# A change to a kernel

A Trainium2 kernel in raw Bass. Each change is traced through the code before it is run; then its result is given, and at the end why.

## The inputs

From the reference program:

~~~python
kernel_name = 'mk_macaron_d1_jaxref_r8_d90e26'
~~~

The reference program's inputs, by name, type and shape:

~~~text
L0_attn_resid_stream: float32 [4, 512, 128]
L0_attn_attn_mask: int32 [2, 256]
L0_attn_W_q: float32 [16, 128, 64]
L0_attn_W_k: float32 [16, 128, 64]
L0_attn_W_v: float32 [16, 128, 64]
L0_attn_W_o: float32 [16, 64, 128]
L0_attn_b_q: float32 [16, 64]
L0_attn_b_k: float32 [16, 64]
L0_attn_b_v: float32 [16, 64]
L0_attn_b_o: float32 [128]
L0_attn_ln_w: float32 [128]
L0_attn_ln_b: float32 [128]
L0_ffn_ln_g: float32 [128]
L0_ffn_ln_b: float32 [128]
L0_ffn_attn_w: float32 [128, 128]
L0_ffn_attn_b: float32 [128]
L0_ffn_gate_w: float32 [128, 8]
L0_ffn_w1: float32 [8, 128, 512]
L0_ffn_b1: float32 [8, 512]
L0_ffn_w2: float32 [8, 512, 128]
L0_ffn_b2: float32 [8, 128]
L0_ffn_next_w: float32 [128, 128]
L0_ffn_next_b: float32 [128]
~~~

## The kernel

This version passes the check below.

~~~python
from contextlib import ExitStack
import concourse.bass as bass
from concourse import mybir
ALU = mybir.AluOpType
ACT = mybir.ActivationFunctionType
F32 = mybir.dt.float32
F32R = mybir.dt.float32r
P = 128
EPS = 1e-5
NEG = -1e30
BIG = 3e38
def macaron_kernel(nc, resid, W_q, W_k, W_v, W_o, b_q, b_k, b_v, b_o, aln_w, aln_b,
                   ln_g, ln_b, attn_w, attn_b, w1, b1, w2, b2, next_w, next_b, out):
    B, S, D = resid.shape
    H, _, DH = W_q.shape
    E, _, DFF = w1.shape
    NT = B * S // P
    TB = S // P
    FC = DFF // P
    NP = H // 2
    MB = NT // E
    G = B * NP
    SCALE = DH ** -0.5
    CPP = 2 * TB
    assert D == P and 2 * DH == P and S == 512 and MB == 2 and TB == 4 and NP == 8
    PT_CHUNKS = [[(0, 0)], [(1, 0), (3, 384)], [(2, 0)]]
    PT_WIDTH = [512, 512, 256]
    PT_AT = [0, 512, 1024]
    PT_OF_KEY = {0: 0, 1: 512, 3: 896, 2: 1024}
    Q_AT = [0, 128, 384, 768]
    HW = 1280
    NW = 4
    C_LNG, C_LNB, C_ATTNB, C_NEXTB, C_ALNW, C_ALNB = range(6)
    C_B2 = 6
    C_B1 = C_B2 + E
    C_BQ = C_B1 + E * FC
    C_BK = C_BQ + NP
    NCONST = C_BK + NP
    PEELED = 5
    PAIRS_OF_SEQUENCES = ((0, 2), (1, 3))
    def misc(b, p, what):
        if isinstance(b, int) and b == 0 and p < 2:
            return 4 + 4 * p + ("k", "q", "v", "x").index(what)
        if p < 2:
            return b * 26 + (4 + 3 * p + ("k", "q", "v", "out").index(what))
        if p == 2:
            return b * 26 + (11 + ("out", "k", "q", "v").index(what))
        return b * 26 + (15 + 3 * (p - 3) + ("k", "q", "v").index(what))
    LAST_OUT = misc(B - 1, 6, "v")
    NORMS = [(b, which) for pair in PAIRS_OF_SEQUENCES for which in (0, 1) for b in pair]
    NORMS += [(0, 0), (2, 0), (0, 1), (2, 1), (1, 0), (1, 1), (3, 0), (3, 1)]
    LOOP_NORMS = len(NORMS)
    def norms_up_to(phase, b, which):
        if phase < 2:
            return NORMS.index((b, which), 8 * phase) + 1
        return LOOP_NORMS + 2 * b + which + 1
    with ExitStack() as ctx:
        def sb(name, shape, dt=F32):
            return ctx.enter_context(nc.sbuf_tensor(name, shape, dt))
        def sem(name):
            return ctx.enter_context(nc.semaphore(name))
        banks = [ctx.enter_context(nc.psum_tensor(f"bank{i}", [P, 512], F32)) for i in range(8)]
        ident = sb("ident", [P, P])
        mask = sb("mask", [P, S])
        const_rows = sb("const_rows", [NCONST, P])
        consts = sb("consts", [P, NCONST])
        half_pow = sb("half_pow", [P, TB])
        bv_row = sb("bv_row", [P, H * DH])
        bo_row = sb("bo_row", [P, D])
        wproj_hi = sb("wproj_hi", [P, 3, H * DH], F32R)
        wproj_lo = sb("wproj_lo", [P, 3, H * DH], F32R)
        wo = sb("wo", [P, NP, D])
        wattn = sb("wattn", [P, D])
        wnext = sb("wnext", [P, D])
        w1_sb = sb("w1_sb", [P, NW, DFF])
        w2_sb = sb("w2_sb", [P, NW, FC, D])
        x_res = sb("x_res", [P, NT, D])
        x_norm = sb("x_norm", [P, NT, D])
        x_norm2 = sb("x_norm2", [P, NT, D])
        stats = sb("stats", [P, 2, TB, 6])
        st_sum, st_diff, st_m2, st_mean, st_diff2, st_var4, st_var, st_rstd = (
            sb(f"st_{name}", [P, 2, TB]) for name in ("sum", "diff", "m2", "mean", "diff2", "var4", "var", "rstd"))
        xT = sb("xT", [P, B, S])
        x0T = sb("x0T", [P, B, S])
        xT_hi = sb("xT_hi", [P, B, S], F32R)
        xT_lo = sb("xT_lo", [P, B, S], F32R)
        xcur_hi = sb("xcur_hi", [P, S], F32R)
        xcur_lo = sb("xcur_lo", [P, S], F32R)
        oT = sb("oT", [P, 2, S])
        q_hi = sb("q_hi", [P, 2, S], F32R)
        q_lo = sb("q_lo", [P, 2, S], F32R)
        k_hi = sb("k_hi", [P, 2, S], F32R)
        k_lo = sb("k_lo", [P, 2, S], F32R)
        v_sb = sb("v_sb", [P, TB, H * DH])
        prob = sb("prob", [P, 2, 2, HW])
        probT = sb("probT", [P, 2, 2, HW])
        wproj = probT[:].rearrange("p a b c -> p (a b c)")[:, 0:3 * H * DH].rearrange("p (i c) -> p i c", i=3)
        hT = prob[:].rearrange("p a b c -> p (a b c)")[:, 0:2 * FC * MB * P].rearrange("p (a c t) -> p a c t", a=2, c=FC)
        yT = x_norm[:].rearrange("p (b t) d -> p b (t d)", b=B)
        neg_max = sb("neg_max", [P, 2, CPP])
        row_sum = sb("row_sum", [P, 2, CPP])
        row_rec = sb("row_rec", [P, 2, CPP])
        zT = sb("zT", [P, NP, S])
        x_in = sem("x_in")
        rows_in = sem("rows_in")
        bv_in = sem("bv_in")
        bo_in = sem("bo_in")
        bo_added = sem("bo_added")
        wproj_in = sem("wproj_in")
        wo_in = sem("wo_in")
        wdense_in = sem("wdense_in")
        expert_in = [sem(f"expert_in{i}") for i in range(NW)]
        pool_init = sem("pool_init")
        ident_ready = sem("ident_ready")
        mask_ready = sem("mask_ready")
        wsplit_hi = sem("wsplit_hi")
        wsplit_ready = sem("wsplit_ready")
        consts_T = sem("consts_T")
        consts_ready = sem("consts_ready")
        stats_done = sem("stats_done")
        norm_math = sem("norm_math")
        var_ready = sem("var_ready")
        rstd_ready = sem("rstd_ready")
        normed = sem("normed")
        nT_full = sem("nT_full")
        x0T_full = sem("x0T_full")
        nT_ready = sem("nT_ready")
        x0T_ready = sem("x0T_ready")
        attn_full = sem("attn_full")
        xattn_ready = sem("xattn_ready")
        h_full = sem("h_full")
        h_ready = sem("h_ready")
        y_full = sem("y_full")
        y_ready = sem("y_ready")
        next_full = sem("next_full")
        o_ready = sem("o_ready")
        oback_full = sem("oback_full")
        resid_done = sem("resid_done")
        out_done = sem("out_done")
        xin_full = sem("xin_full")
        xin_ready = sem("xin_ready")
        xhi_ready = sem("xhi_ready")
        xlo_ready = sem("xlo_ready")
        xcur_in = sem("xcur_in")
        misc_full = sem("misc_full")
        misc_free = sem("misc_free")
        qk_hi_ready = sem("qk_hi_ready")
        s_full = sem("s_full")
        s_masked = sem("s_masked")
        exp_done = sem("exp_done")
        rec_ready = sem("rec_ready")
        prob_ready = sem("prob_ready")
        pt_full = [sem("pt_full0"), sem("pt_full1")]
        pt_evac = [sem("pt_evac0"), sem("pt_evac1")]
        pv_done = sem("pv_done")
        z_ready = sem("z_ready")
        MISC = banks[0]
        SCORE = banks[1:5]
        PT = banks[5:7]
        ZT = banks[7]
        X0_BANK = [banks[1], banks[3]]
        N_BANK = [banks[2], banks[4]]
        H_BANK = [banks[5:7], (banks[0], banks[7])]
        Y_BANK = [banks[1], banks[2]]
        O_BANK = [banks[0], banks[7]]
        x_dram = resid.rearrange("b (t p) d -> p (b t) d", p=P)
        out_dram = out.rearrange("b (t p) d -> p (b t) d", p=P)
        def walk(eng, step):
            for p in range(PEELED):
                step(0, p)
            with eng.Fori(0, B - 1) as b:
                for p in range(PEELED, NP):
                    step(b, p)
                for p in range(PEELED):
                    step(b + 1, p)
            for p in range(PEELED, NP):
                step(B - 1, p)
        def first(b, p, n):
            return isinstance(b, int) and b * NP + p < n
        def last(b, p):
            return isinstance(b, int) and b == B - 1 and p == NP - 1
        def last_b(b):
            return isinstance(b, int) and b == B - 1
        def before(b, p, n):
            return (b, p - n) if p >= n else (b - 1, p - n + NP)
        block = ctx.enter_context(nc.Block())
        @block.sync
        def _(sp):
            for b in (0, 2, 1, 3):
                sp.dma_start(x_res[:, b * TB:(b + 1) * TB, :], x_dram[:, b * TB:(b + 1) * TB, :]).then_inc(x_in, 16)
            row = lambda v: v.rearrange("(a d) -> a d", d=P)
            for at, src in ((C_LNG, row(ln_g)), (C_LNB, row(ln_b)), (C_ATTNB, row(attn_b)), (C_NEXTB, row(next_b)),
                            (C_ALNW, row(aln_w)), (C_ALNB, row(aln_b)), (C_B2, b2),
                            (C_B1, b1.rearrange("e (c d) -> (e c) d", d=P)),
                            (C_BQ, b_q.rearrange("(j t) e -> j (t e)", t=2)),
                            (C_BK, b_k.rearrange("(j t) e -> j (t e)", t=2))):
                sp.dma_start(const_rows[at:at + src.shape[0], :], src).then_inc(rows_in, 16)
            sp.dma_start(wattn[:], attn_w).then_inc(wdense_in, 16)
            sp.dma_start(wnext[:], next_w).then_inc(wdense_in, 16)
            def load_expert(f, e):
                if f * E + e >= NW:
                    sp.wait_ge(y_full, f * E + e - NW + 1)
                sp.dma_start(w1_sb[:, e % NW, :], w1[e]).then_inc(expert_in[e % NW], 16)
                sp.dma_start(w2_sb[:, e % NW, :, :], w2[e].rearrange("(c p) d -> p c d", p=P)
                             ).then_inc(expert_in[e % NW], 16)
            for e in range(NW):
                load_expert(0, e)
            for i, w in enumerate((W_q, W_k, W_v)):
                sp.dma_start(wproj[:, i, :].rearrange("p (h e) -> p h e", h=H),
                             w.rearrange("h d e -> d h e")).then_inc(wproj_in, 16)
            sp.dma_start(wo[:], W_o.rearrange("(j t) e d -> (t e) j d", t=2)).then_inc(wo_in, 16)
            sp.dma_start(bv_row[:], b_v.rearrange("(a h) e -> a (h e)", a=1).broadcast_to([P, H * DH])
                         ).then_inc(bv_in, 16)
            sp.dma_start(bo_row[:], row(b_o).broadcast_to([P, D])).then_inc(bo_in, 16)
            for e in range(NW, E):
                load_expert(0, e)
            def stage_x(b):
                for dst, src in ((xcur_hi, xT_hi), (xcur_lo, xT_lo)):
                    sp.dma_start(dst[:].bitcast(F32), src[:, bass.ds(b, 1), :].rearrange("p a s -> p (a s)").bitcast(F32)
                                 ).then_inc(xcur_in, 16)
            sp.wait_ge(xhi_ready, 1)
            sp.wait_ge(xlo_ready, 1)
            stage_x(0)
            for e in range(NW):
                load_expert(1, e)
            sp.wait_ge(xlo_ready, B)
            with sp.Fori(1, B) as b:
                sp.wait_ge(misc_free, b * 26 + (misc(0, 5, "v") + 1 - 26))
                stage_x(b)
            for e in range(NW, E):
                load_expert(1, e)
            for n, b in enumerate((0, 2, 1, 3)):
                sp.wait_ge(resid_done, B + n + 1)
                sp.dma_start(out_dram[:, b * TB:(b + 1) * TB, :], x_res[:, b * TB:(b + 1) * TB, :]).then_inc(out_done, 16)
            sp.wait_ge(out_done, 16 * B)
        @block.gpsimd
        def _(pool):
            pool.memset(ident[:], 0.0).then_inc(pool_init, 1)
            pool.memset(mask[:], 0.0).then_inc(pool_init, 1)
            pool.memset(half_pow[:], -0.5).then_inc(pool_init, 1)
            pool.wait_ge(pool_init, 3)
            pool.affine_select(out=ident[:], in_=ident[:], compare_op=ALU.not_equal, fill=1.0, base=0,
                               pattern=[[-1, P]], channel_multiplier=1).then_inc(ident_ready, 1)
            tri = mask[:, S - P:S]
            pool.affine_select(out=tri, in_=tri, compare_op=ALU.is_ge, fill=NEG, base=0,
                               pattern=[[-1, P]], channel_multiplier=1).then_inc(mask_ready, 1)
            def rstd(n, par):
                pool.wait_ge(var_ready, n + 1)
                pool.tensor_tensor(st_rstd[:, par, :], st_var[:, par, :], half_pow[:], ALU.pow).then_inc(rstd_ready, 1)
            for n in range(8):
                rstd(n, n % 2)
            pool.wait_ge(wproj_in, 48)
            for i in range(3):
                pool.tensor_copy(wproj_hi[:, i, :], wproj[:, i, :]).then_inc(wsplit_hi, 1)
            for i in range(3):
                pool.wait_ge(wsplit_hi, i + 1)
                pool.tensor_tensor(wproj_lo[:, i, :], wproj[:, i, :], wproj_hi[:, i, :],
                                   ALU.subtract).then_inc(wsplit_ready, 1)
            for n in range(8, 12):
                rstd(n, n % 2)
            def add_bo(b):
                pool.wait_ge(normed, TB * norms_up_to(1, b, 0))
                for t in range(b * TB, (b + 1) * TB):
                    pool.tensor_tensor(x_res[:, t, :], x_res[:, t, :], bo_row[:], ALU.add).then_inc(bo_added, 1)
            pool.wait_ge(bo_in, 16)
            def divide(g, p, half):
                pool.wait_ge(rec_ready, g * 2 + (half + 1))
                for s in range(4 * half, 4 * half + 4):
                    qi, h = TB - 1 - s // 2, s % 2
                    chunk = prob[:, p % 2, h, Q_AT[qi]:Q_AT[qi] + P * (qi + 1)]
                    pool.tensor_tensor(chunk, chunk, row_rec[:, p % 2, s:s + 1].broadcast_to([P, P * (qi + 1)]),
                                       ALU.mult).then_inc(prob_ready, 1)
            def step(b, p):
                g = b * NP + p
                if not first(b, p, 1):
                    divide(g - 1, p + 1, 1)
                divide(g, p, 0)
                if isinstance(b, int) and b == 0 and p < 2:
                    rstd(12 + 2 * p, 0)
                    rstd(13 + 2 * p, 1)
                    add_bo(2 * p + 1)
                    add_bo(2 * p)
                if p in (2, 3) and not first(b, p, NP):
                    rstd(b * 2 + (LOOP_NORMS - 2 + p - 2), p - 2)
            walk(pool, step)
            divide(G - 1, NP - 1, 1)
            rstd(LOOP_NORMS + 2 * B - 2, 0)
            rstd(LOOP_NORMS + 2 * B - 1, 1)
        @block.scalar
        def _(act):
            def norm_affine(f, k):
                for j, b in enumerate(PAIRS_OF_SEQUENCES[k]):
                    act.wait_ge(nT_full, 4 * f + 2 * k + j + 1)
                    act.activation(xT[:, b, :], N_BANK[j][:], ACT.Identity, scale=consts[:, C_LNG:C_LNG + 1],
                                   bias=consts[:, C_LNB:C_LNB + 1]).then_inc(nT_ready, 1)
            def ffn(f):
                def hidden(e):
                    par = e % 2
                    for c in range(FC):
                        if c % 2 == 0:
                            act.wait_ge(h_full, ((f * E + e) * FC + c) // 2 + 1)
                        act.activation(hT[:, par, c, :], H_BANK[par][c // 2][:, (c % 2) * 256:(c % 2) * 256 + 256],
                                       ACT.Gelu, bias=consts[:, C_B1 + e * FC + c:C_B1 + e * FC + c + 1]
                                       ).then_inc(h_ready, 1)
                def output(e):
                    k, i = e // TB, e % TB
                    act.wait_ge(y_full, f * E + e + 1)
                    act.activation(yT[:, k:k + 3:2, i * P:(i + 1) * P],
                                   Y_BANK[e % 2][:, 0:MB * P].rearrange("p (m t) -> p m t", m=MB), ACT.Identity,
                                   bias=consts[:, C_B2 + e:C_B2 + e + 1]).then_inc(y_ready, 1)
                def experts(k):
                    hidden(TB * k)
                    for e in range(TB * k, TB * k + TB):
                        if e + 1 < TB * k + TB:
                            hidden(e + 1)
                        output(e)
                def last_gelu(k):
                    for j in range(2):
                        n = 4 * f + 2 * k + j
                        act.wait_ge(next_full, n + 1)
                        if n >= 2:
                            act.wait_ge(oback_full, n - 1)
                        act.activation(oT[:, j, :], O_BANK[j][:], ACT.Gelu,
                                       bias=consts[:, C_NEXTB:C_NEXTB + 1]).then_inc(o_ready, 1)
                if f == 0:
                    norm_affine(0, 0)
                experts(0)
                norm_affine(f, 1)
                last_gelu(0)
                experts(1)
                if f == 0:
                    for j, b in enumerate((0, 2)):
                        act.wait_ge(xin_ready, j + 1)
                        high(b)
                last_gelu(1)
            def high(b):
                act.copy(xT_hi[:, b, :], xT[:, b, :]).then_inc(xhi_ready, 1)
            act.wait_ge(consts_T, 1)
            act.copy(consts[:], banks[7][:, 0:NCONST]).then_inc(consts_ready, 1)
            act.wait_ge(consts_ready, 1)
            ffn(0)
            def qk_high(use, hi, par, col):
                act.wait_ge(misc_full, use + 1)
                act.activation(hi[:, par, :], MISC[:], ACT.Identity, bias=consts[:, col:col + 1]).then_inc(qk_hi_ready, 1)
            def exp_chunk(g, p, s):
                qi, h = TB - 1 - s // 2, s % 2
                act.wait_ge(s_masked, g * CPP + s + 1)
                chunk = prob[:, p % 2, h, Q_AT[qi]:Q_AT[qi] + P * (qi + 1)]
                act.activation(chunk, chunk, ACT.Exp, bias=neg_max[:, p % 2, s:s + 1], scale=-1.0,
                               accum_out=row_sum[:, p % 2, s:s + 1]).then_inc(exp_done, 1)
            def evac_pt(b, p, k):
                g = b * NP + p
                act.wait_ge(pt_full[1], g * 3 + k // 2 + 1)
                h, c = k // 3, k % 3
                act.copy(probT[:, p % 2, h, PT_AT[c]:PT_AT[c] + PT_WIDTH[c]], PT[1][:, 0:PT_WIDTH[c]]).then_inc(pt_evac[1], 1)
            def evac_z(b, p):
                act.wait_ge(pv_done, b * NP + p + 1)
                if p == 0 and not first(b, p, NP):
                    act.wait_ge(misc_full, misc(b, 2, "out") + 1)
                act.copy(zT[:, p, :], ZT[:]).then_inc(z_ready, 1)
            def step(b, p):
                g = b * NP + p
                nxt, par = (p + 1) % NP, (p + 1) % 2
                exp_chunk(g, p, 0)
                exp_chunk(g, p, 1)
                if not last(b, p):
                    qk_high(misc(b, p, "k"), k_hi, par, C_BK + nxt)
                exp_chunk(g, p, 2)
                exp_chunk(g, p, 3)
                if not first(b, p, 2):
                    evac_z(*before(b, p, 2))
                if not last(b, p):
                    qk_high(misc(b, p, "q"), q_hi, par, C_BQ + nxt)
                exp_chunk(g, p, 4)
                exp_chunk(g, p, 5)
                if not first(b, p, 1):
                    evac_pt(*before(b, p, 1), 1)
                    evac_pt(*before(b, p, 1), 3)
                exp_chunk(g, p, 6)
                exp_chunk(g, p, 7)
                if not first(b, p, 1):
                    evac_pt(*before(b, p, 1), 5)
                if isinstance(b, int) and b == 0 and p < 2:
                    act.wait_ge(misc_free, misc(0, p, "x") + 1)
                    high(2 * p + 1)
            qk_high(2, k_hi, 0, C_BK)
            qk_high(3, q_hi, 0, C_BQ)
            walk(act, step)
            evac_z(B - 1, NP - 2)
            for k in (1, 3, 5):
                evac_pt(B - 1, NP - 1, k)
            norm_affine(1, 0)
            evac_z(B - 1, NP - 1)
            ffn(1)
        @block.vector
        def _(dve):
            def tile(x, b, t):
                if isinstance(b, int):
                    return x[:, b * TB + t, :]
                return x[:, bass.ds(b * TB + t, 1), :].rearrange("p a d -> p (a d)")
            def norm_stats(n, par, b, src):
                for t in range(TB):
                    dve.bn_stats(stats[:, par, t, :], tile(src, b, t)).then_inc(stats_done, 1)
                dve.wait_ge(stats_done, n * TB + TB)
                mean_e, m2_e, mean_o, m2_o = (stats[:, par, :, k] for k in (1, 2, 4, 5))
                total, diff, m2, mean, diff2, var4, var = (
                    x[:, par, :] for x in (st_sum, st_diff, st_m2, st_mean, st_diff2, st_var4, st_var))
                dve.tensor_tensor(total, mean_e, mean_o, ALU.add).then_inc(norm_math, 1)
                dve.tensor_tensor(diff, mean_e, mean_o, ALU.subtract).then_inc(norm_math, 1)
                dve.tensor_tensor(m2, m2_e, m2_o, ALU.add).then_inc(norm_math, 1)
                dve.wait_ge(norm_math, n * 6 + 2)
                dve.tensor_tensor(diff2, diff, diff, ALU.mult).then_inc(norm_math, 1)
                dve.tensor_scalar(mean, total, 0.5, None, ALU.mult).then_inc(norm_math, 1)
                dve.wait_ge(norm_math, n * 6 + 4)
                dve.scalar_tensor_tensor(var4, m2, 4.0 / D, diff2, ALU.mult, ALU.add).then_inc(norm_math, 1)
                dve.wait_ge(norm_math, n * 6 + 6)
                dve.tensor_scalar(var, var4, 0.25, EPS, ALU.mult, ALU.add).then_inc(var_ready, 1)
            def norm_apply(n, par, b, src, dst):
                dve.wait_ge(rstd_ready, n + 1)
                for t in range(TB):
                    dve.tensor_scalar(tile(dst, b, t), tile(src, b, t), st_mean[:, par, t:t + 1],
                                      st_rstd[:, par, t:t + 1], ALU.subtract, ALU.mult).then_inc(normed, 1)
            def norm_pair(n, pair):
                for j in range(2):
                    norm_stats(n + j, j, pair[j], x_res)
                for j in range(2):
                    norm_apply(n + j, j, pair[j], x_res, x_norm)
                    dve.wait_ge(normed, TB * (n + j + 1))
                    norm_stats(n + 2 + j, j, pair[j], x_norm)
                for j in range(2):
                    norm_apply(n + 2 + j, j, pair[j], x_norm, x_norm2)
            def front(f, k):
                for j, b in enumerate(PAIRS_OF_SEQUENCES[k]):
                    dve.wait_ge(x0T_full, 4 * f + 2 * k + j + 1)
                    dve.tensor_scalar(x0T[:, b, :], X0_BANK[j][:], consts[:, C_ATTNB:C_ATTNB + 1], None,
                                      ALU.add).then_inc(x0T_ready, 1)
            def front_add(f, k):
                for j, b in enumerate(PAIRS_OF_SEQUENCES[k]):
                    dve.wait_ge(attn_full, 4 * f + 2 * k + j + 1)
                    dve.wait_ge(x0T_ready, 4 * f + 2 * k + j + 1)
                    dve.tensor_tensor(x0T[:, b, :], N_BANK[j][:], x0T[:, b, :], ALU.add).then_inc(xattn_ready, 1)
            def residual(f, k):
                for j, b in enumerate(PAIRS_OF_SEQUENCES[k]):
                    dve.wait_ge(oback_full, 4 * f + 2 * k + j + 1)
                    tiles = x_res[:, b * TB:(b + 1) * TB, :].rearrange("p t d -> p (t d)")
                    dve.scalar_tensor_tensor(tiles, O_BANK[j][:], 0.5, tiles, ALU.mult, ALU.add).then_inc(resid_done, 1)
            def x_affine(b, bank):
                return dve.tensor_scalar(xT[:, b, :], bank[:], consts[:, C_ALNW:C_ALNW + 1],
                                         consts[:, C_ALNB:C_ALNB + 1], ALU.mult, ALU.add)
            def x_low(b, n):
                dve.wait_ge(xhi_ready, n)
                dve.tensor_tensor(xT_lo[:, b, :], xT[:, b, :], xT_hi[:, b, :], ALU.subtract).then_inc(xlo_ready, 1)
            dve.wait_ge(x_in, 16 * B)
            norm_pair(0, (0, 2))
            dve.wait_ge(consts_ready, 1)
            front(0, 0)
            front_add(0, 0)
            norm_pair(4, (1, 3))
            front(0, 1)
            front_add(0, 1)
            residual(0, 0)
            dve.wait_ge(resid_done, 2)
            norm_pair(8, (0, 2))
            for j, b in enumerate((0, 2)):
                dve.wait_ge(xin_full, j + 1)
                x_affine(b, banks[3 + j]).then_inc(xin_ready, 1)
            for j, b in enumerate((0, 2)):
                x_low(b, j + 1)
            residual(0, 1)
            dve.wait_ge(resid_done, B)
            dve.wait_ge(bv_in, 16)
            dve.wait_ge(mask_ready, 1)
            chunks_wanted = dve.alloc_register("chunks_wanted")
            dve.reg_mov(chunks_wanted, PEELED * CPP + 1)
            def evac_v(t, half, use):
                dve.wait_ge(misc_full, use + 1)
                cols = slice(half * 512, half * 512 + 512)
                dve.tensor_tensor(v_sb[:, t, cols], MISC[:], bv_row[:, cols], ALU.add).then_inc(misc_free, 1)
            def qk_low(count, lo, hi, par, col):
                dve.wait_ge(qk_hi_ready, count)
                dve.scalar_tensor_tensor(lo[:, par, :], MISC[:], consts[:, col:col + 1], hi[:, par, :],
                                         ALU.add, ALU.subtract).then_inc(misc_free, 1)
            def mask_max(b, p, s, *also):
                g = b * NP + p
                qi, h = TB - 1 - s // 2, s % 2
                w = P * (qi + 1)
                wanted = g * CPP + s + 1 if isinstance(g, int) else dve.snap(chunks_wanted)
                for other in also:
                    dve.wait_ge(*other)
                dve.wait_ge(s_full, wanted)
                if not isinstance(g, int):
                    dve.reg_add(chunks_wanted, chunks_wanted, 1)
                dve.tensor_tensor_reduce(prob[:, p % 2, h, Q_AT[qi]:Q_AT[qi] + w], SCORE[s % 4][:, 0:w],
                                         mask[:, S - w:S], -SCALE, BIG, ALU.add, ALU.min,
                                         neg_max[:, p % 2, s:s + 1]).then_inc(s_masked, 1)
            def reciprocals(g, p, half):
                dve.wait_ge(exp_done, g * CPP + (4 * half + 4))
                cols = slice(4 * half, 4 * half + 4)
                dve.reciprocal(row_rec[:, p % 2, cols], row_sum[:, p % 2, cols]).then_inc(rec_ready, 1)
            def evac_pt(b, p, k):
                g = b * NP + p
                dve.wait_ge(pt_full[0], g * 3 + k // 2 + 1)
                h, c = k // 3, k % 3
                dve.tensor_copy(probT[:, p % 2, h, PT_AT[c]:PT_AT[c] + PT_WIDTH[c]], PT[0][:, 0:PT_WIDTH[c]]
                                ).then_inc(pt_evac[0], 1)
            def add_out(b, half, use):
                dve.wait_ge(misc_full, use + 1)
                tiles = x_res[:, bass.ds(b * TB + half * 2, 2), :].rearrange("p t d -> p (t d)")
                dve.tensor_tensor(tiles, MISC[:, 0:2 * P], tiles, ALU.add).then_inc(misc_free, 1)
            def step(b, p):
                g = b * NP + p
                nxt, par = (p + 1) % NP, (p + 1) % 2
                if first(b, p, 3) and p == 2:
                    dve.wait_ge(bo_added, NT)
                peeled_start = isinstance(b, int) and b == 0 and p < 2
                norms = not first(b, p, NP)
                n = b * 2 + (LOOP_NORMS - 2)
                if norms and p == 2:
                    add_out(b - 1, 1, misc(b, 2, "out"))
                mask_max(b, p, 0)
                mask_max(b, p, 1)
                if not first(b, p, 1):
                    reciprocals(g - 1, par, 1)
                if not last(b, p):
                    qk_low(g * 2 + 3, k_lo, k_hi, par, C_BK + nxt)
                mask_max(b, p, 2)
                mask_max(b, p, 3)
                reciprocals(g, p % 2, 0)
                if not last(b, p):
                    qk_low(g * 2 + 4, q_lo, q_hi, par, C_BQ + nxt)
                if peeled_start:
                    norm_stats(12 + 2 * p, 0, 2 * p + 1, x_res)
                mask_max(b, p, 4)
                mask_max(b, p, 5)
                if not first(b, p, 1):
                    evac_pt(*before(b, p, 1), 0)
                if not (last_b(b) and p >= 6):
                    half, t = (1, p - 2) if 2 <= p <= 5 else (0, (p - 6) % NP)
                    evac_v(t, half, misc(b, p, "v"))
                if not first(b, p, 1):
                    evac_pt(*before(b, p, 1), 2)
                if peeled_start:
                    norm_apply(12 + 2 * p, 0, 2 * p + 1, x_res, x_norm)
                    dve.wait_ge(normed, TB * (13 + 2 * p))
                    norm_stats(13 + 2 * p, 1, 2 * p + 1, x_norm)
                if norms and p == 3:
                    norm_apply(n, 0, b - 1, x_res, x_norm)
                mask_max(b, p, 6, *[(normed, n * TB + TB)] * (norms and p == 3))
                mask_max(b, p, 7)
                if not first(b, p, 1):
                    evac_pt(*before(b, p, 1), 4)
                if peeled_start:
                    norm_apply(13 + 2 * p, 1, 2 * p + 1, x_norm, x_norm2)
                    dve.wait_ge(misc_full, misc(0, p, "x") + 1)
                    x_affine(2 * p + 1, MISC).then_inc(misc_free, 1)
                    x_low(2 * p + 1, 3 + p)
                if norms and p == 1:
                    add_out(b - 1, 0, misc(b, 1, "out"))
                if norms and p == 2:
                    norm_stats(n, 0, b - 1, x_res)
                if norms and p == 3:
                    norm_stats(n + 1, 1, b - 1, x_norm)
                if norms and p == 4:
                    norm_apply(n + 1, 1, b - 1, x_norm, x_norm2)
            for t in range(2):
                evac_v(t, 0, t)
            qk_low(1, k_lo, k_hi, 0, C_BK)
            qk_low(2, q_lo, q_hi, 0, C_BQ)
            walk(dve, step)
            reciprocals(G - 1, (NP - 1) % 2, 1)
            for k in (0, 2, 4):
                evac_pt(B - 1, NP - 1, k)
            front(1, 0)
            front_add(1, 0)
            for half in range(2):
                add_out(B - 1, half, LAST_OUT + half)
            dve.wait_ge(misc_free, LAST_OUT + 2)
            n = LOOP_NORMS + 2 * B - 2
            norm_stats(n, 0, B - 1, x_res)
            norm_apply(n, 0, B - 1, x_res, x_norm)
            dve.wait_ge(normed, n * TB + TB)
            norm_stats(n + 1, 1, B - 1, x_norm)
            norm_apply(n + 1, 1, B - 1, x_norm, x_norm2)
            front(1, 1)
            front_add(1, 1)
            residual(1, 0)
            residual(1, 1)
        @block.tensor
        def _(pe):
            def split_matmul(out_ap, hi_w, lo_w, hi_x, lo_x):
                pe.matmul(out_ap, lo_w, hi_x, start=True, stop=False)
                pe.matmul(out_ap, hi_w, lo_x, start=False, stop=False)
                return pe.matmul(out_ap, hi_w, hi_x, start=False, stop=True)
            def transpose_tiles(bank, src):
                for t in range(TB):
                    ins = pe.transpose(bank[:, t * P:(t + 1) * P], src(t), ident[:])
                return ins
            def front_transposes(f, k):
                pair = PAIRS_OF_SEQUENCES[k]
                if k == 1:
                    pe.wait_ge(y_ready, f * E + TB)
                for which, bank, full in ((0, X0_BANK, x0T_full), (1, N_BANK, nT_full)):
                    src = (x_norm, x_norm2)[which]
                    for j, b in enumerate(pair):
                        pe.wait_ge(normed, TB * norms_up_to(2 * f, b, which))
                        transpose_tiles(bank[j], lambda t: src[:, b * TB + t, :]).then_inc(full, 1)
            def attn_dense(f, k):
                for j, b in enumerate(PAIRS_OF_SEQUENCES[k]):
                    pe.wait_ge(nT_ready, 4 * f + 2 * k + j + 1)
                    pe.matmul(N_BANK[j][:], wattn[:], xT[:, b, :], start=True, stop=True).then_inc(attn_full, 1)
            def hidden(f, e):
                par, k, i = e % 2, e // TB, e % TB
                pe.wait_ge(expert_in[e % NW], 32 * (f * E // NW + e // NW + 1))
                x_e = x0T[:, k:k + 3:2, i * P:(i + 1) * P]
                for c in range(FC):
                    ins = pe.matmul(H_BANK[par][c // 2][:, (c % 2) * 256:(c % 2) * 256 + 256].rearrange(
                        "p (m t) -> p m t", m=MB), w1_sb[:, e % NW, c * P:(c + 1) * P], x_e, start=True, stop=True)
                    if c % 2 == 1:
                        ins.then_inc(h_full, 1)
            def output(f, e):
                par = e % 2
                if e % TB >= 2:
                    pe.wait_ge(y_ready, f * E + e - 1)
                for c in range(FC):
                    pe.wait_ge(h_ready, (f * E + e) * FC + c + 1)
                    ins = pe.matmul(Y_BANK[par][:, 0:MB * P], w2_sb[:, e % NW, c, :], hT[:, par, c, :],
                                    start=(c == 0), stop=(c == FC - 1))
                ins.then_inc(y_full, 1)
            def experts(f, k):
                pe.wait_ge(xattn_ready, 4 * f + 2 * k + 2)
                hidden(f, TB * k)
                for e in range(TB * k, TB * k + TB):
                    if e + 1 < TB * k + TB:
                        if k == 1 and e == TB:
                            pe.wait_ge(resid_done, 4 * f + 2)
                        if f == 1 and e == 0:
                            pe.wait_ge(misc_free, LAST_OUT + 2)
                        hidden(f, e + 1)
                    output(f, e)
            def next_dense(f, k):
                pe.wait_ge(y_ready, f * E + TB * k + TB)
                for j, b in enumerate(PAIRS_OF_SEQUENCES[k]):
                    pe.matmul(O_BANK[j][:], wnext[:], yT[:, b, :], start=True, stop=True).then_inc(next_full, 1)
            def back(f, k):
                for j in range(2):
                    pe.wait_ge(o_ready, 4 * f + 2 * k + j + 1)
                    transpose_tiles(O_BANK[j], lambda t: oT[:, j, t * P:(t + 1) * P]).then_inc(oback_full, 1)
            def ffn_from_experts(f):
                experts(f, 0)
                front_transposes(f, 1)
                next_dense(f, 0)
                attn_dense(f, 1)
                back(f, 0)
                experts(f, 1)
            pe.wait_ge(ident_ready, 1)
            pe.wait_ge(rows_in, 16 * 10)
            pe.transpose(banks[7][:, 0:NCONST], const_rows[:], ident[0:NCONST, 0:NCONST]).then_inc(consts_T, 1)
            pe.wait_ge(consts_ready, 1)
            front_transposes(0, 0)
            pe.wait_ge(wdense_in, 32)
            attn_dense(0, 0)
            ffn_from_experts(0)
            for j, b in enumerate((0, 2)):
                pe.wait_ge(normed, TB * norms_up_to(1, b, 1))
                transpose_tiles(banks[3 + j], lambda t: x_norm2[:, b * TB + t, :]).then_inc(xin_full, 1)
            next_dense(0, 1)
            back(0, 1)
            def project_v(t, half, use):
                if use > 0 if isinstance(use, int) else True:
                    pe.wait_ge(misc_free, use)
                cols = slice(half * 512, half * 512 + 512)
                rows = slice(t * P, (t + 1) * P)
                split_matmul(MISC[:], xcur_hi[:, rows], xcur_lo[:, rows],
                             wproj_hi[:, 2, cols], wproj_lo[:, 2, cols]).then_inc(misc_full, 1)
            def project_qk(b, p, which, use):
                pe.wait_ge(misc_free, use)
                cols = slice(p * P, (p + 1) * P)
                x_hi, x_lo = (x[:, bass.ds(b, 1), :].rearrange("p a s -> p (a s)") for x in (xT_hi, xT_lo))
                split_matmul(MISC[:], wproj_hi[:, which, cols], wproj_lo[:, which, cols],
                             x_hi, x_lo).then_inc(misc_full, 1)
            def scores(b, p, qi):
                g = b * NP + p
                s = 2 * (TB - 1 - qi)
                if not (first(b, p, 1) and s < 4):
                    pe.wait_ge(s_masked, g * CPP + (s - 2))
                w = max(P * (qi + 1), 256)
                q = slice(qi * P, (qi + 1) * P)
                for n, (a, c) in enumerate(((q_lo, k_hi), (q_hi, k_lo), (q_hi, k_hi))):
                    for h in range(2):
                        rows = slice(h * DH, (h + 1) * DH)
                        ins = pe.matmul(SCORE[(s + h) % 4][:, 0:w], a[rows, p % 2, q], c[rows, p % 2, 0:w],
                                        start=(n == 0), stop=(n == 2))
                        if n == 2:
                            ins.then_inc(s_full, 1)
            def transposes(b, p, k):
                g = b * NP + p
                h, c = k // 3, k % 3
                pe.wait_ge(prob_ready, g * CPP + (7 if h == 0 else 8))
                if not (first(b, p, 1) and k < 2):
                    pe.wait_ge(pt_evac[k % 2], g * 3 + k // 2)
                for key, at in PT_CHUNKS[c]:
                    for qi in range(key, TB):
                        ins = pe.transpose(PT[k % 2][:, at + (qi - key) * P:at + (qi - key + 1) * P],
                                           prob[:, p % 2, h, Q_AT[qi] + key * P:Q_AT[qi] + (key + 1) * P], ident[:])
                ins.then_inc(pt_full[k % 2], 1)
            def times_v(b, p):
                g = b * NP + p
                for e in range(2):
                    pe.wait_ge(pt_evac[e], g * 3 + 3)
                if isinstance(g, int) and g > 0:
                    pe.wait_ge(z_ready, g)
                for key in range(TB):
                    w = S - key * P
                    for h in range(2):
                        cols = slice(p * P + h * DH, p * P + (h + 1) * DH)
                        ins = pe.matmul(ZT[h * DH:(h + 1) * DH, key * P:S], v_sb[:, key, cols],
                                        probT[:, p % 2, h, PT_OF_KEY[key]:PT_OF_KEY[key] + w],
                                        start=(key == 0), stop=(key == TB - 1))
                ins.then_inc(pv_done, 1)
            def out_proj(b, half, use):
                pe.wait_ge(misc_free, use)
                if half == 0:
                    pe.wait_ge(z_ready, b * NP + NP)
                for t in range(2):
                    tokens = slice((2 * half + t) * P, (2 * half + t + 1) * P)
                    for p in range(NP):
                        ins = pe.matmul(MISC[:, t * P:(t + 1) * P], zT[:, p, tokens], wo[:, p, :],
                                        start=(p == 0), stop=(p == NP - 1))
                ins.then_inc(misc_full, 1)
            def step(b, p):
                nb, nxt = (b, p + 1) if p + 1 < NP else (b + 1, 0)
                for k in range(2):
                    use = 2 + k if first(b, p, 1) else misc(*before(b, p, 1), "kq"[k])
                    pe.wait_ge(misc_free, use + 1)
                if p == 2 and not first(b, p, NP):
                    out_proj(b - 1, 1, misc(b, p, "out"))
                scores(b, p, 3)
                if not last(b, p):
                    project_qk(nb, nxt, 1, misc(b, p, "k"))
                scores(b, p, 2)
                if not first(b, p, 2):
                    times_v(*before(b, p, 2))
                if not last(b, p):
                    project_qk(nb, nxt, 0, misc(b, p, "q"))
                scores(b, p, 1)
                if not first(b, p, 1):
                    transposes(*before(b, p, 1), 0)
                    transposes(*before(b, p, 1), 1)
                if not (last_b(b) and p >= 6):
                    if p == 6:
                        pe.wait_ge(xcur_in, b * 32 + 64)
                    half, t = (1, p - 2) if 2 <= p <= 5 else (0, (p - 6) % NP)
                    project_v(t, half, misc(b, p, "v"))
                if not first(b, p, 1):
                    transposes(*before(b, p, 1), 2)
                    transposes(*before(b, p, 1), 3)
                if p == 1 and not first(b, p, NP):
                    out_proj(b - 1, 0, misc(b, p, "out"))
                scores(b, p, 0)
                if not first(b, p, 1):
                    transposes(*before(b, p, 1), 4)
                    transposes(*before(b, p, 1), 5)
                if isinstance(b, int) and b == 0 and p < 2:
                    pe.wait_ge(normed, TB * norms_up_to(1, 2 * p + 1, 1))
                    pe.wait_ge(misc_free, misc(0, p, "x"))
                    transpose_tiles(MISC, lambda t: x_norm2[:, (2 * p + 1) * TB + t, :]).then_inc(misc_full, 1)
            pe.wait_ge(wsplit_ready, 3)
            pe.wait_ge(xcur_in, 32)
            pe.wait_ge(resid_done, B - 1)
            for t in range(2):
                project_v(t, 0, t)
            pe.wait_ge(wo_in, 16)
            project_qk(0, 0, 1, 2)
            project_qk(0, 0, 0, 3)
            walk(pe, step)
            times_v(B - 1, NP - 2)
            for k in range(6):
                transposes(B - 1, NP - 1, k)
            front_transposes(1, 0)
            times_v(B - 1, NP - 1)
            out_proj(B - 1, 0, LAST_OUT)
            attn_dense(1, 0)
            out_proj(B - 1, 1, LAST_OUT + 1)
            ffn_from_experts(1)
            next_dense(1, 1)
            back(1, 1)
_INS = ['L0_attn_resid_stream', 'L0_attn_W_q', 'L0_attn_W_k', 'L0_attn_W_v', 'L0_attn_W_o', 'L0_attn_b_q',
        'L0_attn_b_k', 'L0_attn_b_v', 'L0_attn_b_o', 'L0_attn_ln_w', 'L0_attn_ln_b', 'L0_ffn_ln_g', 'L0_ffn_ln_b',
        'L0_ffn_attn_w', 'L0_ffn_attn_b', 'L0_ffn_w1', 'L0_ffn_b1', 'L0_ffn_w2', 'L0_ffn_b2', 'L0_ffn_next_w',
        'L0_ffn_next_b']
def kernel(**inputs):
    import numpy as _np
    import concourse.bacc as _bacc
    from concourse import mybir as _mybir
    from concourse.bass_utils import run_bass_kernel_spmd as _run
    nc = _bacc.Bacc("TRN2", target_bir_lowering=False, num_devices=1)
    arrays, args = {}, []
    for name in _INS:
        a = _np.ascontiguousarray(inputs[name])
        arrays[f"in_{name}"] = a
        args.append(nc.dram_tensor(f"in_{name}", a.shape, _mybir.dt.from_np(a.dtype), kind="ExternalInput").ap())
    shape = inputs['L0_attn_resid_stream'].shape
    args.append(nc.dram_tensor("out_x", shape, _mybir.dt.float32, kind="ExternalOutput").ap())
    macaron_kernel(nc, *args)
    r = _run(nc, [arrays], core_ids=[0])
    return r.results[0]["out_x"]
~~~

## The check

Each version is built for the chip and then run in the instruction-level simulator with its race detector on. The run must end, and the outputs must be finite and agree with the reference within bounds. A version can fail by a data race, a semaphore race, a deadlock, NaN or inf, wrong values, a read of memory that it has not written, or a refusal by the build. The simulator fills memory that was never written with NaN and refuses most reads of bytes that still belong to an earlier tile.

## Change 1, to the kernel above

~~~diff
--- before.py
+++ after.py
@@ -274,9 +274,10 @@
                 g = b * NP + p
                 if not first(b, p, 1):
                     divide(g - 1, p + 1, 1)
+                if isinstance(b, int) and b == 0 and p < 2:
+                    rstd(12 + 2 * p, 0)
                 divide(g, p, 0)
                 if isinstance(b, int) and b == 0 and p < 2:
-                    rstd(12 + 2 * p, 0)
                     rstd(13 + 2 * p, 1)
                     add_bo(2 * p + 1)
                     add_bo(2 * p)
@@ -361,25 +362,27 @@
             def step(b, p):
                 g = b * NP + p
                 nxt, par = (p + 1) % NP, (p + 1) % 2
+                before_1 = not first(b, p, 1)
+                if not last(b, p):
+                    qk_high(misc(b, p, "k"), k_hi, par, C_BK + nxt)
                 exp_chunk(g, p, 0)
                 exp_chunk(g, p, 1)
+                exp_chunk(g, p, 2)
                 if not last(b, p):
-                    qk_high(misc(b, p, "k"), k_hi, par, C_BK + nxt)
-                exp_chunk(g, p, 2)
+                    qk_high(misc(b, p, "q"), q_hi, par, C_BQ + nxt)
+                if before_1:
+                    evac_pt(*before(b, p, 1), 1)
                 exp_chunk(g, p, 3)
+                if before_1:
+                    evac_pt(*before(b, p, 1), 3)
                 if not first(b, p, 2):
                     evac_z(*before(b, p, 2))
-                if not last(b, p):
-                    qk_high(misc(b, p, "q"), q_hi, par, C_BQ + nxt)
                 exp_chunk(g, p, 4)
                 exp_chunk(g, p, 5)
-                if not first(b, p, 1):
-                    evac_pt(*before(b, p, 1), 1)
-                    evac_pt(*before(b, p, 1), 3)
+                if before_1:
+                    evac_pt(*before(b, p, 1), 5)
                 exp_chunk(g, p, 6)
                 exp_chunk(g, p, 7)
-                if not first(b, p, 1):
-                    evac_pt(*before(b, p, 1), 5)
                 if isinstance(b, int) and b == 0 and p < 2:
                     act.wait_ge(misc_free, misc(0, p, "x") + 1)
                     high(2 * p + 1)
@@ -515,39 +518,49 @@
                 peeled_start = isinstance(b, int) and b == 0 and p < 2
                 norms = not first(b, p, NP)
                 n = b * 2 + (LOOP_NORMS - 2)
+                before_1 = not first(b, p, 1)
+                if norms and p == 3:
+                    norm_apply(n, 0, b - 1, x_res, x_norm)
+                if before_1:
+                    reciprocals(g - 1, par, 1)
                 if norms and p == 2:
                     add_out(b - 1, 1, misc(b, 2, "out"))
                 mask_max(b, p, 0)
                 mask_max(b, p, 1)
-                if not first(b, p, 1):
-                    reciprocals(g - 1, par, 1)
                 if not last(b, p):
                     qk_low(g * 2 + 3, k_lo, k_hi, par, C_BK + nxt)
                 mask_max(b, p, 2)
                 mask_max(b, p, 3)
-                reciprocals(g, p % 2, 0)
-                if not last(b, p):
-                    qk_low(g * 2 + 4, q_lo, q_hi, par, C_BQ + nxt)
                 if peeled_start:
                     norm_stats(12 + 2 * p, 0, 2 * p + 1, x_res)
                 mask_max(b, p, 4)
                 mask_max(b, p, 5)
-                if not first(b, p, 1):
+                if before_1:
                     evac_pt(*before(b, p, 1), 0)
-                if not (last_b(b) and p >= 6):
-                    half, t = (1, p - 2) if 2 <= p <= 5 else (0, (p - 6) % NP)
-                    evac_v(t, half, misc(b, p, "v"))
-                if not first(b, p, 1):
+                if not last(b, p):
+                    qk_low(g * 2 + 4, q_lo, q_hi, par, C_BQ + nxt)
+                if before_1:
                     evac_pt(*before(b, p, 1), 2)
                 if peeled_start:
                     norm_apply(12 + 2 * p, 0, 2 * p + 1, x_res, x_norm)
                     dve.wait_ge(normed, TB * (13 + 2 * p))
                     norm_stats(13 + 2 * p, 1, 2 * p + 1, x_norm)
+                also = []
+                if norms and p == 2:
+                    also = [(misc_free, misc(b, 2, "out") + 1)]
                 if norms and p == 3:
-                    norm_apply(n, 0, b - 1, x_res, x_norm)
-                mask_max(b, p, 6, *[(normed, n * TB + TB)] * (norms and p == 3))
+                    also = [(normed, n * TB + TB)]
+                mask_max(b, p, 6, *also)
+                reciprocals(g, p % 2, 0)
                 mask_max(b, p, 7)
-                if not first(b, p, 1):
+                if norms and p == 4:
+                    norm_apply(n + 1, 1, b - 1, x_norm, x_norm2)
+                if norms and p == 2:
+                    norm_stats(n, 0, b - 1, x_res)
+                if not (last_b(b) and p >= 6):
+                    half, t = (1, p - 2) if 2 <= p <= 5 else (0, (p - 6) % NP)
+                    evac_v(t, half, misc(b, p, "v"))
+                if before_1:
                     evac_pt(*before(b, p, 1), 4)
                 if peeled_start:
                     norm_apply(13 + 2 * p, 1, 2 * p + 1, x_norm, x_norm2)
@@ -556,12 +569,8 @@
                     x_low(2 * p + 1, 3 + p)
                 if norms and p == 1:
                     add_out(b - 1, 0, misc(b, 1, "out"))
-                if norms and p == 2:
-                    norm_stats(n, 0, b - 1, x_res)
                 if norms and p == 3:
                     norm_stats(n + 1, 1, b - 1, x_norm)
-                if norms and p == 4:
-                    norm_apply(n + 1, 1, b - 1, x_norm, x_norm2)
             for t in range(2):
                 evac_v(t, 0, t)
             qk_low(1, k_lo, k_hi, 0, C_BK)
@@ -732,34 +741,35 @@
                 for k in range(2):
                     use = 2 + k if first(b, p, 1) else misc(*before(b, p, 1), "kq"[k])
                     pe.wait_ge(misc_free, use + 1)
+                before_1 = not first(b, p, 1)
+                scores(b, p, 3)
                 if p == 2 and not first(b, p, NP):
                     out_proj(b - 1, 1, misc(b, p, "out"))
-                scores(b, p, 3)
+                scores(b, p, 2)
                 if not last(b, p):
                     project_qk(nb, nxt, 1, misc(b, p, "k"))
-                scores(b, p, 2)
                 if not first(b, p, 2):
                     times_v(*before(b, p, 2))
+                scores(b, p, 1)
                 if not last(b, p):
                     project_qk(nb, nxt, 0, misc(b, p, "q"))
-                scores(b, p, 1)
-                if not first(b, p, 1):
+                if before_1:
                     transposes(*before(b, p, 1), 0)
                     transposes(*before(b, p, 1), 1)
+                scores(b, p, 0)
+                if before_1:
+                    transposes(*before(b, p, 1), 2)
+                    transposes(*before(b, p, 1), 3)
                 if not (last_b(b) and p >= 6):
                     if p == 6:
                         pe.wait_ge(xcur_in, b * 32 + 64)
                     half, t = (1, p - 2) if 2 <= p <= 5 else (0, (p - 6) % NP)
                     project_v(t, half, misc(b, p, "v"))
-                if not first(b, p, 1):
-                    transposes(*before(b, p, 1), 2)
-                    transposes(*before(b, p, 1), 3)
+                if before_1:
+                    transposes(*before(b, p, 1), 4)
+                    transposes(*before(b, p, 1), 5)
                 if p == 1 and not first(b, p, NP):
                     out_proj(b - 1, 0, misc(b, p, "out"))
-                scores(b, p, 0)
-                if not first(b, p, 1):
-                    transposes(*before(b, p, 1), 4)
-                    transposes(*before(b, p, 1), 5)
                 if isinstance(b, int) and b == 0 and p < 2:
                     pe.wait_ge(normed, TB * norms_up_to(1, 2 * p + 1, 1))
                     pe.wait_ge(misc_free, misc(0, p, "x"))
~~~

### Trace

1. Hunks in order.
 - Pool `step`: `rstd(12 + 2 * p, 0)` moves ahead of `divide(g, p, 0)`. It touches var_ready, rstd_ready, rec_ready.
 - ACT `step`: `qk_high` for k goes first and the one for q goes after exp 2. `evac_pt` 1, 3, 5 move earlier and `evac_z` goes after `evac_pt` 3. It touches MISC, PT[1], ZT, k_hi/q_hi, probT, zT.
 - DVE `step`, first part: `norm_apply(n, ...)` at p == 3 and `reciprocals(g - 1, par, 1)` go to the top. `reciprocals(g, p % 2, 0)` goes between mask_max 6 and 7, q's `qk_low` after `evac_pt` 0, and `evac_v` after mask_max 7. A new `also` waits on misc_free at p == 2.
 - DVE, second part: `norm_stats(n)` (p == 2) and `norm_apply(n + 1)` (p == 4) move before `evac_v`.
 - PE `step`: scores 3, 2, 1, 0 each move earlier. out_proj half 1 follows scores 3, and `project_v` follows transposes 3. out_proj half 0 follows transposes 5.

2. Pool hunk: can it stall? In peeled step 0 DVE runs mask_max 0 to 3, `norm_stats(12)`, mask_max 4 and 5, `qk_low` q, then `norm_apply(12)`, which waits rstd_ready 13. Only later comes `reciprocals(0, 0, 0)`. Pool's `divide(0,0,0)` needs rec_ready 1, so the old Pool order would have cycled here. With rstd first, Pool needs only var_ready 13, from `norm_stats(12)`. `rstd(13)` stays after divide, and DVE's `norm_apply(13)` follows mask_max 7, so rec_ready is already given. At p = 1 Pool first does `divide(0, 1)` on rec_ready 2, signalled at the top of DVE step 1. Closed.

3. MISC order. At p == 2 PE issues out, k, q, v. `misc` gives 11, 12, 13, 14, and DVE frees through add_out, qk_low k, qk_low q, evac_v. At p == 1 past the first sequence all three use k, q, v, out: 7, 8, 9, 10. In peeled step 0 it is k, q, v, x: 4, 5, 6, 7, and `project_qk` of step 1 waits 8. The qk_hi_ready counts g*2+3 and g*2+4 still follow k then q on ACT. Closed.

4. Deadlock, middle step g. PE scores 3 waits s_masked 8g-2 and scores 2 waits 8g, both from step g-1. Project k then needs only the MISC frees of step g-1, or at p == 2 add_out's.
 - ACT `qk_high` k at its head is therefore fed without any exp of step g. DVE does mask_max 0, 1, qk_low k, mask_max 2, 3.
 - times_v(g-2) needs pt_evac 3(g-2)+3 on both semaphores, given in step g-1. Scores 1 waits 8g+2. Project q waits for qk_low k.
 - ACT exp 0, 1, 2 and high q proceed. Transposes 0, 1 need prob_ready of g-1, hence rec_ready from the top of DVE step g. Scores 0 waits 8g+4, from mask_max 3.
 - ACT evac_pt 1, exp 3, evac_pt 3. Transposes 2 needs DVE's evac_pt 0, after mask_max 5, which scores 1 feeds. Transposes 3 needs evac_pt 1.
 - DVE qk_low q, evac_pt 2, mask_max 6. Reciprocals half 0 needs exp_done 8g+4, and exp 3 sits behind evac_pt 1 only.
 - project_v needs qk_low q, transposes 4 needs evac_pt 2, transposes 5 needs evac_pt 3. ACT evac_pt 5 then precedes exp 6, 7, with no return edge to exp 6. No cycle.

5. Steps p = 1, 2, 3 past the first sequence. out_proj half 0 waits z_ready b*8+8 for the finished sequence. ACT's evac_z in step 1 handles (b-1, 7) after times_v in the same PE step. At p == 2 add_out half 1 at the DVE top waits for out_proj, which sits after scores 3 and waits misc_free 11 past the base, given by add_out half 0. At p == 3 `norm_apply(n)` waits rstd_ready n+1. Pool reaches that rstd after `divide(g, p, 0)` of step 2, signalled before `norm_stats(n)`. It does not need the reciprocals half 1 queued behind norm_apply. Closed.

6. ZT overwrite inside the Fori. `times_v` waits z_ready only when `isinstance(g, int)`. Does times_v(g-2) follow evac_z(g-3)? evac_z now comes after `qk_high` q, so misc_free at PE's step head no longer proves it. times_v also waits `pt_evac[e]` to (g-2)*3+3, and the last pt_evac[1] increment is evac_pt 5 in ACT step g-1. ACT issues that after evac_z(g-3), and the Trainium skill's ScalarE queue is strict FIFO, with an increment attached to an engine instruction firing on completion. That wait closes the bank conflict.

7. zT: evac_z of p 0 waits misc_full for out half 1, so out_proj has finished reading. Later slots follow it on ACT. Closed by `misc(b, 2, "out") + 1`.

8. prob, probT, q and k buffers. mask_max of g waits s_full of g, which PE issues after transposes(g-2) of the previous step. evac_pt of g-1 writes the probT half last read by times_v(g-3), in PE step g-1. The early `qk_high` k writes the parity read by scores g-1, and its misc_full increment comes after those scores. Closed by PE program order before the signalling matmul.

9. row_rec: reciprocals(g-1, half 1) now runs before mask_max 0 of step g. Its old reader is divide(g-3, half 1). DVE has passed evac_pt 4 of g-2 in step g-1, whose transpose waited prob_ready of all g-2, later than divide(g-3). For g = 3: transpose 4 of g=1 waited at least 15, past the 8 of divide(0). row_sum is covered by exp_done 8(g-1)+8. Half 0, now later, sits behind the same facts.

10. Same-engine reads on DVE. The Trainium skill says the drain does not protect a read-after-write. `norm_stats(n)` reads x_res after add_out, and the new `also` waits misc_free b*26+12, exactly add_out half 1's increment. x_norm is covered by normed 4n+4 before mask_max 6 of step 3. Moved `norm_apply(n + 1)` reads x_norm after that wait, and st_mean is covered by norm_math before var. `norm_apply(n)` reads st_mean and st_rstd after rstd_ready. Closed.

11. v_sb: times_v(b, 0) in step 2 needs t = 3 half 0 from step 1, and times_v(b, 4) in step 6 needs t = 3 half 1 from step 5. Both follow project k, whose misc_free wait covers those evac_v. Overwrites: half 0 begins in step 6 after times_v(b, 3) in step 5. Half 1 begins in step 2 after times_v(b-1, 7) in step 1. xcur waits are unchanged in count.

12. SCORE banks keep their waits (8g-2, 8g, 8g+2, 8g+4). PT banks keep an own evacuator each, and `chunks_wanted` still advances one per mask_max in order. The tail is fed as before: evac_z(B-1, 5) is in ACT's last step, ahead of times_v(B-1, 6). Operands and engines are unaltered.

13. No fault found. The riskiest change is the ZT overwrite in the loop after evac_z moved behind q's high half. The wait `pe.wait_ge(pt_evac[e], g * 3 + 3)` closes it, since evac_pt 5 stays behind evac_z on ACT. The forecast is a pass.

Verdict before the run: it passes the check (chance of passing: 88 in 100).

### Result

The version passed the check.

## Why change 1 passed

A near version deadlocked:

~~~text
DeadlockException: Deadlock detected!
simulate(): machine quiescent with 41 timeline(s) still parked — deadlock:
  core 0 I-112: parked on SemWait { wait: SyncWait { sync_type: semaphore, id: 142, ant_name: Some("xlo_ready"), wait_mode: sem_ge_imm, wait_value: Some(4), wait_reg: None }, receive_overhead_ns: 0 }
  core 0 I-1722: parked on SemWait { wait: SyncWait { sync_type: semaphore, id: 122, ant_name: Some("rstd_ready"), wait_mode: sem_ge_imm, wait_value: Some(13), wait_reg: None }, receive_overhead_ns: 7 }
[cut]
~~~

From that version to this one:

~~~diff
--- before.py
+++ after.py
@@ -275,7 +275,8 @@
                 if not first(b, p, 1):
                     divide(g - 1, p + 1, 1)
+                if isinstance(b, int) and b == 0 and p < 2:
+                    rstd(12 + 2 * p, 0)
                 divide(g, p, 0)
                 if isinstance(b, int) and b == 0 and p < 2:
-                    rstd(12 + 2 * p, 0)
                     rstd(13 + 2 * p, 1)
                     add_bo(2 * p + 1)
~~~

The order could most easily have broken in peeled step 0. DVE's `reciprocals(g, p % 2, 0)` now follows `norm_apply(12 + 2 * p, 0, ...)`, whose first line is `dve.wait_ge(rstd_ready, n + 1)`: 13 for n = 12. Pool's `divide(g, p, 0)` waits for rec_ready 1, which comes only from those reciprocals.

With `rstd(12 + 2 * p, 0)` placed before that divide, Pool needs only var_ready 13. DVE's `norm_stats(12)` has already given it, so Pool signals rstd_ready 13 and DVE goes on to the reciprocals.

In the near version this line stands after the divide. Its message shows an instruction parked on rstd_ready 13, which fits that DVE wait. Pool is then likely parked on rec_ready 1, though the visible message does not name it. The park on xlo_ready 4 fits `sp.wait_ge(xlo_ready, B)`, which lies downstream: the x_low calls of the peeled steps never come.

The rule comes from the code: each in-order stream must signal before the wait that depends on it. `rstd(13 + 2 * p, 1)` may stay after the divide, because DVE waits for it only after mask_max 7, when the reciprocals are issued. No chip run is shown.

The trace in hindsight. The forecast was right. Step 2 decided it: it found the cycle that the old Pool order would make, with the right values 13 and 1, and the near version's message agrees with it.

Step 9 gives one number loosely: "transpose 4 of g=1 waited at least 15". For k = 4, `h` is 1, so the wait is g * CPP + 8 = 16; 15 belongs to the h = 0 transposes. The conclusion stands, since 16 is also past the 8 of divide(0).

The pass agrees with the closures on ZT in step 6 and on the added misc_free wait in step 10, in the simulator only; a chip is not run.

To carry over. When a signalling instruction moves later in one engine's stream, behind a wait on a second engine, list what the second engine waits for before it meets that wait, and trace the peeled first steps with real semaphore values.
